# A change to a kernel

A Trainium2 kernel in raw Bass. Each change is traced through the code before it is run; then its result is given, and at the end why.

## The inputs

From the reference program:

~~~python
kernel_name = 'mk_seq_preln_d1_jaxref_r8_6383b8'
~~~

The reference program's inputs, by name, type and shape:

~~~text
L0_attn_x: float32 [8, 512, 128]
L0_attn_Wq: float32 [128, 128]
L0_attn_bq: float32 [128]
L0_attn_Wk: float32 [128, 128]
L0_attn_bk: float32 [128]
L0_attn_Wv: float32 [128, 128]
L0_attn_bv: float32 [128]
L0_attn_q_scale: float32 [8]
L0_attn_q_bias: float32 [8]
L0_attn_k_scale: float32 [8]
L0_attn_k_bias: float32 [8]
L0_attn_v_scale: float32 [8]
L0_attn_v_bias: float32 [8]
L0_attn_Wo: float32 [128, 128]
L0_attn_bo: float32 [128]
L0_ffn_w_gate: int32 [384, 128]
L0_ffn_w_up: int32 [384, 128]
L0_ffn_w_down: int32 [128, 384]
~~~

## The kernel

This version passes the check below. Parts that the changes do not touch are left out, as marked.

~~~python
import numpy as np
import concourse.bass as bass
from concourse import mybir
from contextlib import ExitStack
F32 = mybir.dt.float32
F16 = mybir.dt.float16
I32 = mybir.dt.int32
ALU = mybir.AluOpType
ACT = mybir.ActivationFunctionType
AX = mybir.AxisListType
B, S, D = 8, 512, 128
NH, HD = 16, 8
HID = 384
P = 128
NT = S // P
NF = HID // P
NG = 4
NU = NG * NT
STRIP = 32
HC = HD + 1
NO = 2
SLOTS = 4
SHIFT_SLOT = SLOTS - 1
SHIFT_UNITS = (2.0 ** 15, 2.0 ** 5, 1.0)
SHIFTS = len(SHIFT_UNITS)
LN_EPS, HEAD_EPS = 1e-5, 1e-6
W_SCALE = float(np.float32(1.0 / 127.0))
SCORE_BOUND = 60.0
RSQRT_SEED = float(0x5F3759DF)
UNIT = float(1 << 23)
BIAS = 127
TOP = 13
BOTH_EXPO = 2.0 * (2 * TOP + BIAS)
PLACES = [[(0, 0, 1, 2), (1, 0, 2, 2)], [(0, 2, 1, 1), (1, 1, 1, 1)]]
WARM_UP = 18
WARM_AGAIN = 12
STACK_DMAS = 2
PART_DMAS = sum(len(p) for p in PLACES)
SIDE = {0: ["a_v"], 1: ["a_rq"], 2: ["b_OT1", "a_rk"], 3: ["e_xT", "b_onT"], 4: ["b_Wo"], 5: ["e_q"], 6: ["e_k"],
        7: ["b_x2T"], 8: ["b_g0"], 9: ["b_u0"], 10: ["b_g1", "c_OT0"], 11: ["b_u1"],
        12: ["b_g2"], 13: ["b_u2"], 14: ["b_d0"], 15: ["b_d1"]}
BANK = {"a_v": 1, "a_rq": 2, "b_OT1": 0, "a_rk": 1, "e_xT": 0, "b_onT": 2, "b_Wo": 1, "e_q": 2, "e_k": 0, "b_x2T": 1,
        "b_g0": 2, "b_u0": 0, "b_g1": 1, "c_OT0": 2, "b_u1": 0, "b_g2": 1, "b_u2": 2, "b_d0": 0}
FIRST_SIDE = {1: ["f_xT"], 2: ["f_q"], 3: ["f_k"], 4: ["a_v"], 6: ["e_xT"], 8: ["a_rq"], 9: ["a_rk", "e_q"], 10: ["e_k"],
              11: ["c_OT0"]}
BANK.update({"f_xT": 0, "f_q": 2, "f_k": 0})
SECOND_HALVES = {"b_d1": "b_d0"}
PHASES = {"first": "face", "loop": "abce", "near": "abc", "last": "bc"}
TURNS_AHEAD = {"e": 2, "f": 1, "a": 1, "c": 0, "b": -1}
PROLOGUE = [("e_xT", -2), ("e_q", -2), ("e_k", -2), ("a_v", -1), ("a_rq", -1), ("a_rk", -1)]
def slots_of(phase):
    return FIRST_SIDE if phase == "first" else SIDE
def pieces_of(phase):
    return [p for u in range(NU) for p in slots_of(phase).get(u, [])
            if p[0] in PHASES[phase] and p not in SECOND_HALVES]
def sequence_of(piece, i):
    return i + TURNS_AHEAD[piece[0]]
def occupants_before(phase, i, piece):
    def same_bank(p):
        return BANK[p] == BANK[piece]
    own = [p for p in pieces_of(phase) if same_bank(p)]
    k = own.index(piece)
    if k:
        return [(own[k - 1], sequence_of(own[k - 1], i))]
    if phase == "first":
        p, turn = [(p, turn) for p, turn in PROLOGUE if same_bank(p)][-1]
        return [(p, sequence_of(p, turn))]
    lasts = {[p for p in pieces_of(ph) if same_bank(p)][-1]
             for ph in {"loop": ["first", "loop"], "near": ["loop"], "last": ["near"]}[phase]}
    return [(p, sequence_of(p, i - 1)) for p in sorted(lasts)]
def occupant_in_prologue(k):
    piece = PROLOGUE[k][0]
    same = [(p, turn) for p, turn in PROLOGUE[:k] if BANK[p] == BANK[piece]]
    return [(p, sequence_of(p, turn)) for p, turn in same[-1:]]
def at_least(eng, sem, value):
    if not (isinstance(value, int) and value <= 0):
        eng.wait_ge(sem, value)
def wait_apart(eng, sem, value, passed):
    at_least(eng, sem, value)
    eng.sem_inc(passed, 1)
def build(nc, x_d, Wq_d, bq_d, Wk_d, bk_d, Wv_d, bv_d, qs_d, qb_d, ks_d, kb_d, vs_d, vb_d, Wo_d, bo_d,
          wg_d, wu_d, wd_d, parts_d, out_d):
    ctx = ExitStack()
    with ctx:
        def sb(name, shape, dt=F32):
            return ctx.enter_context(nc.sbuf_tensor(name, shape, dt))
        def ps(name, shape, dt=F32):
            return ctx.enter_context(nc.psum_tensor(name, shape, dt))
        def sem(name):
            return ctx.enter_context(nc.semaphore(name))
        ident = sb("ident", [P, P])
# ... lines 92 to 107 left out
        wgT = sb("wgT", [P, NF, P])
        wuT = sb("wuT", [P, NF, P])
# ... lines 110 to 159 left out
        osb = sb("osb", [P, S])
        rinv = sb("rinv", [P, 2, NT, NG])
        on = sb("on", [P, NT, D])
# ... lines 163 to 173 left out
        x2n = sb("x2n", [P, NT, D])
        x2T = sb("x2T", [P, S])
# ... lines 176 to 179 left out
        scores = ps("scores", [P, 4, S])
        oacc = ps("oacc", [P, S])
        side = ps("side", [P, 3, S])
# ... lines 183 to 200 left out
        out_stored = sem("out_stored")
# ... lines 202 to 256 left out
        on_done = sem("on_done")
        mx_filled = sem("mx_filled")
        mx_taken = sem("mx_taken")
        mxT_filled = sem("mxT_filled")
        mx_part_done = sem("mx_part_done")
        mx_rest_done = sem("mx_rest_done")
        onT_filled = sem("onT_filled")
        onT_done = sem("onT_done")
        xbo_done = sem("xbo_done")
        Wo_filled = sem("Wo_filled")
        x2_done = sem("x2_done")
        stats2_done = sem("stats2_done")
        mv2_done = sem("mv2_done")
        ve2_done = sem("ve2_done")
        rs2_done = sem("rs2_done")
        x2n_done = sem("x2n_done")
        x2T_filled = sem("x2T_filled")
        x2T_done = sem("x2T_done")
        g_filled = sem("g_filled")
        u_filled = sem("u_filled")
        tanh_done = sem("tanh_done")
        ga_done = sem("ga_done")
        h_done = sem("h_done")
        d_filled = sem("d_filled")
        y_done = sem("y_done")
        read_out = {"xT": (xnT_done, 1, 0), "q": (qkc_done, 2, 0), "k": (qkc_done, 2, 1), "v": (vc_done, 1, 0),
                    "rq": (qkf_done, 2, 0), "rk": (qkf_done, 2, 1),
                    "onT": (onT_done, 1, 0), "Wo": (x2_done, 1, 0), "x2T": (x2T_done, 1, 0), "d0": (y_done, 1, 0)}
        read_out.update({f"OT{o}": (on_done, NO, o) for o in range(NO)})
        read_out.update({f"g{j}": (ga_done, NF, j) for j in range(NF)})
        read_out.update({f"u{j}": (h_done, NF, j) for j in range(NF)})
        x_t = x_d.rearrange("b (p t) d -> b p t d", t=NT)
        out_t = out_d.rearrange("b (p t) d -> b p t d", t=NT)
        head_vec = [qs_d, qb_d, ks_d, kb_d, vs_d, vb_d]
        N_W, N_QK_AFF, N_AUX = 3, 4, 2 + 2
        OTs = [side[:, 1, :], side[:, 0, :]]
        onTs = [scores[:, 1, :], scores[:, 2, :]]
        Wos = [scores[:, 0, :], scores[:, 3, :]]
        x2Ts = [side[:, 2, :], oacc[:, :]]
        last_gates = [scores[:, j, :] for j in range(NF)]
        last_ups = [scores[:, 3, :], side[:, 0, :], side[:, 1, :]]
        last_downs = [oacc[:, 0:D], side[:, 2, 0:D], scores[:, 0, 0:D], scores[:, 1, 0:D]]
        HALF_TILES = NT // 2
        half_cols = [slice(0, S // 2), slice(S // 2, S)]
        half_tiles = [range(0, HALF_TILES), range(HALF_TILES, NT)]
        GROUP_DMAS = 2 * SLOTS
        def own_part(eng, which, part, stack):
            if which == 0:
                eng.wait_ge((own_q_high, own_q_low)[part], 1)
            else:
                eng.wait_ge(part_done, part + 1)
            for w, slot, step, n in PLACES[part]:
                if w == which:
                    for r in range(slot, slot + step * n, step):
                        eng.dma_start(stack[r:P:SLOTS, 0, :], parts[0:STRIP, part, which, :]).then_inc(group_loaded, 16)
                    src = parts[:, part:part + 1, which, :]
                    eng.dma_start(parts_d[which, :, slot:slot + step * (n - 1) + 1:step, :],
                                  src if n == 1 else src.broadcast_to((P, n, S))).then_inc(parts_stored, 16)
        def load_second_group(eng, which, stack):
            eng.wait_ge(parts_stored, 16 * PART_DMAS)
            eng.wait_ge(shift_stored, 32)
            src = parts_d[which].rearrange("(c q) r s -> (q r) c s", c=NG)
            eng.dma_start(stack[:, 1, :], src[:, 1, :]).then_inc(stackA_loaded, 16)
        block = ctx.enter_context(nc.Block())
        @block.sync
        def _(sp):
            def load_x(b):
                if not (isinstance(b, int) and b == 0):
                    wait_apart(sp, xn_done, NT * (1 if isinstance(b, int) and b == 2 else b), passed)
                sp.dma_start(x_in[:, :, :], x_t[b, :, :, :]).then_inc(x_loaded, 16)
            def store_parts(b):
                if not (isinstance(b, int) and b == 0):
                    wait_apart(sp, stackB_loaded, 16 * STACK_DMAS * b, passed)
                for part, places in enumerate(PLACES):
                    wait_apart(sp, part_done, 2 * b + part + 1, passed)
                    for which, slot, step, n in places:
                        src = parts[:, part:part + 1, which, :]
                        sp.dma_start(parts_d[which, :, slot:slot + step * (n - 1) + 1:step, :],
                                     src if n == 1 else src.broadcast_to((P, n, S))).then_inc(parts_stored, 16)
            def load_stack(b, half, loaded):
                if isinstance(b, int) and b == 0:
                    assert half == 1
                wait_apart(sp, parts_stored, 16 * PART_DMAS * (b + 1), passed)
                if not (isinstance(b, int) and b == 0):
                    wait_apart(sp, qk_done, 2 * NU * b - (NU if half == 0 else 0), passed)
                for which, stack in ((0, qst), (1, kst)):
                    src = parts_d[which].rearrange("(c q) r s -> (q r) c s", c=NG)
                    sp.dma_start(stack[:, 2 * half:2 * half + 2, :], src[:, 2 * half:2 * half + 2, :])\
                      .then_inc(loaded, 16)
            def load_res(b):
                wait_apart(sp, xbo_done, b, passed)
                sp.dma_start(x_res[:, :, :], x_t[b, :, :, :]).then_inc(xres_loaded, 16)
            def store_out(b):
                wait_apart(sp, y_done, b + 1, passed)
                sp.dma_start(out_t[b, :, :, :], y[:, :, :]).then_inc(out_stored, 16)
            def shift_rows(i):
                sp.wait_ge(mx_part_done, SHIFTS * (i + 1))
                shifts = parts_d[0].rearrange("(h d) r s -> d r h s", d=HD)[0:SHIFTS, SHIFT_SLOT]
                for h in range(NH):
                    sp.dma_start(shifts[:, h, :].rearrange("r (t p) -> t r p", t=NT), mx_parts[NT * h:NT * (h + 1), :, :])\
                      .then_inc(maxes_stored, 16)
                sp.wait_ge(maxes_stored, 16 * NH * (i + 1))
                sp.dma_start(qst[:, :, :], parts_d[0].rearrange("(c q) r s -> (q r) c s", c=NG)).then_inc(shift_loaded, 16)
                sp.wait_ge(shift_loaded, 16 * (i + 1))
                sp.dma_start(parts_d[0, :, SHIFT_SLOT, :], shift_fill[:, 0, :]).then_inc(shift_cleared, 16)
                wait_apart(sp, shift_cleared, 16 * (i + 1), passed)
# ... lines 363 to 366 left out
            def load_affine(k, loaded):
                sp.dma_start(affine[:, k:k + 1],
                             head_vec[k].rearrange("(a d b) -> a d b", a=1, b=1).broadcast_to((NH, HD, 1)))\
                  .then_inc(loaded, 16)
# ... lines 371 to 393 left out
            def turn(i, phase):
                load_stack(i, 1, stackB_loaded)
                with sp.If(needs_max > 0):
                    shift_rows(i)
                if phase in ("first", "loop"):
                    load_x(i + 3)
                if phase != "last":
                    store_parts(i + 1)
                    load_stack(i + 1, 0, stackA_loaded)
                if phase != "first":
                    load_res(i)
                    store_out(i - 1)
            turn(0, "first")
            turn(1, "loop")
            with sp.Fori(2, B - 3) as i:
                turn(i, "loop")
            turn(B - 3, "near")
            turn(B - 2, "near")
            turn(B - 1, "last")
            store_out(B - 1)
            sp.wait_ge(out_stored, 16 * B)
            sp.wait_ge(parts_stored, 16 * PART_DMAS * B)
            with sp.If(needs_max > 0):
                sp.wait_ge(shift_cleared, 16 * B)
        @block.gpsimd
        def _(pool):
            pool.memset(ident[:, :], 0.0).then_inc(filled, 1)
            pool.memset(neg_half[:, :], -0.5).then_inc(filled, 1)
            pool.wait_ge(filled, 2)
            pool.affine_select(out=ident[:, :], in_=ident[:, :], compare_op=ALU.not_equal, fill=1.0, base=0,
                               pattern=[[-1, P]], channel_multiplier=1).then_inc(filled, 1)
            def norm_power(b, mv, ve, rs, mv_done, ve_done, rs_done, half=None):
                tiles, n = (range(NT), 0) if half is None else (half_tiles[half], half)
                ts = slice(tiles[0], tiles[-1] + 1)
                wait_apart(pool, mv_done, NT * b + tiles[-1] + 1, passed)
                pool.tensor_scalar(ve[:, ts], mv[:, ts, 1], LN_EPS, None, ALU.add).then_inc(ve_done, 1)
                pool.wait_ge(ve_done, b + 1 + n)
                pool.tensor_tensor(out=rs[:, ts], in0=ve[:, ts], in1=neg_half[:, ts], op=ALU.pow).then_inc(rs_done, 1)
            def v_squares(b):
                pool.wait_ge(vc_done, b + 1)
                pool.tensor_tensor(out=v_sq[:, :, :], in0=v_c[:, :, :], in1=v_c[:, :, :], op=ALU.mult)\
                    .then_inc(vsq_done, 1)
            def residual(b):
                pool.wait_ge(xres_loaded, 16 * (b + 1))
                at_least(pool, x2_done, b)
                pool.tensor_tensor(out=x_bo[:, :, :], in0=x_res[:, :, :],
                                   in1=bo2_row[:, :].unsqueeze(1).broadcast_to((P, NT, D)), op=ALU.add)\
                    .then_inc(xbo_done, 1)
# ... lines 442 to 450 left out
                def link(ins):
                    steps[0] += 1
                    ins.then_inc(size_step, 1)
                    pool.wait_ge(size_step, steps[0])
# ... lines 455 to 508 left out
                def link(ins):
                    steps[0] += 1
                    ins.then_inc(own_v_step, 1)
                    pool.wait_ge(own_v_step, steps[0])
# ... lines 513 to 528 left out
            def turn(i, phase):
                if "e" in PHASES[phase]:
                    norm_power(i + 2, mv1, ve1, rs1, mv1_done, ve1_done, rs1_done)
                if "a" in PHASES[phase]:
                    v_squares(i + 1)
                if "b" in PHASES[phase]:
                    residual(i - 1)
                    norm_power(i - 1, mv2, ve2, rs2, mv2_done, ve2_done, rs2_done)
# ... lines 537 to 547 left out
        def _(act):
            for k, src in enumerate((Wq_d, Wk_d, Wv_d)):
                act.dma_start(wraw[:, k, :], src).then_inc(w_loaded, 16)
            for k, src in enumerate((bq_d, bk_d, bv_d)):
                act.dma_start(wraw[:, 3 + k, :], src.rearrange("(a n) -> a n", a=1).broadcast_to((P, D)))\
                   .then_inc(b_loaded, 16)
            def floats():
                act.wait_ge(wi_loaded, 48)
                for dst, src, factor in ((wg_f, wg_i, W_SCALE), (wu_f, wu_i, W_SCALE), (wd_f, wd_i, W_SCALE / 2)):
                    act.activation(dst[:, :, :], src[:, :, :], ACT.Copy, scale=factor).then_inc(ints_floated, 1)
            def tanh(b, j, gate):
                act.wait_ge(g_filled, NF * b + j + 1)
                act.activation(th[:, j, :], gate, ACT.Tanh, scale=0.5).then_inc(tanh_done, 1)
            def copy_o(b, o):
                act.wait_ge(pv_done, NU * b + NU // NO * (o + 1))
                at_least(act, OT_filled, NO * b + o)
                act.activation(osb[:, :], oacc[:, :], ACT.Copy).then_inc(osb_done, 1)
            def square(b, w):
                act.wait_ge(qkc_done, 2 * b + w + 1)
                act.activation(qk_sq[:, w, :, :], qk_c[:, w, :, :], ACT.Square).then_inc(qksq_done, 1)
            square(0, 0)
            square(0, 1)
            act.wait_ge(vc_done, 1)
            act.activation(v_sq[:, :, :], v_c[:, :, :], ACT.Square).then_inc(vsq_done, 1)
            floats()
            for m, wT in enumerate((wgT, wuT, wdT)):
                act.wait_ge(wT_filled, m + 1)
                act.activation(wT[:, :, :], scores[:, m, 0:NF * P].rearrange("p (j d) -> p j d", j=NF), ACT.Copy)\
                   .then_inc(wT_copied, 1)
            act.wait_ge(qk_aff_done, 1)
            act.wait_ge(r_filled, 1)
            act.activation(qk_f[:, 0, :], side[:, BANK["a_rq"], :], ACT.Identity, scale=q_aff[:, 0:1], bias=q_aff[:, 1:2])\
               .then_inc(own_q_affine, 1)
            act.activation(parts[:, 0, 0, :], side[:, BANK["a_rq"], :], ACT.Identity, scale=q_aff[:, 0:1],
                           bias=q_aff[:, 1:2]).then_inc(own_q_high, 1)
            own_part(act, 1, 0, kst)
            own_part(act, 1, 1, kst)
            load_second_group(act, 1, kst)
            SQUARES_AT = {6: 0, 7: 1}
            FIRST_SQUARES_AT = {3: (1, 0), 4: (1, 1), 10: (2, 0), 11: (2, 1)}
            TANH_AT = {8: 0, 10: 1, 12: 2}
            def turn(i, phase):
                for u in range(NU):
                    kt = u % NT
                    at_least(act, pv_done, NU * i + u - NT + 1)
                    for c in range(2):
                        act.wait_ge(qk_done, 2 * NU * i + 2 * u + c + 1)
                        act.activation(probs[:, kt, 2 * c:2 * c + 2, :], scores[:, 2 * c:2 * c + 2, :], ACT.Exp)\
                           .then_inc(exp_done, 1)
                    if u == 0 and "b" in PHASES[phase]:
                        copy_o(i - 1, 1)
                    if u == NU // NO:
                        copy_o(i, 0)
                    if phase == "first" and u in FIRST_SQUARES_AT:
                        square(*FIRST_SQUARES_AT[u])
                    if phase == "loop" and u in SQUARES_AT:
                        square(i + 2, SQUARES_AT[u])
                    if "b" in PHASES[phase] and u in TANH_AT:
                        j = TANH_AT[u]
                        tanh(i - 1, j, side[:, BANK[f"b_g{j}"], :])
            turn(0, "first")
            turn(1, "loop")
            with act.Fori(2, B - 2) as i:
                turn(i, "loop")
            turn(B - 2, "near")
            turn(B - 1, "last")
            act.wait_ge(pv_done, NU * B)
            act.wait_ge(OT_filled, NO * (B - 1) + 1)
            for cols in half_cols:
                act.activation(osb[:, cols], oacc[:, cols], ACT.Copy).then_inc(osb_done, 1)
            for j in range(NF):
                tanh(B - 1, j, last_gates[j])
        @block.tensor
        def _(pe):
            pe.wait_ge(filled, 3)
            for _ in range(WARM_UP):
                pe.matmul(scores[:, 3, 0:P], ident[:, :], ident[:, :], start=True, stop=True)
            def prepare_later_weights():
                for m, w in enumerate((wg_f, wu_f, wd_f)):
                    pe.wait_ge(ints_floated, m + 1)
                    for j in range(NF):
                        last = pe.transpose(scores[:, m, j * P:(j + 1) * P], w[:, j, :], ident[:, :])
                    last.then_inc(wT_filled, 1)
            def output_bias_product():
                pe.wait_ge(small_done, 2)
                pe.matmul(oacc[:, 0:D], vb_rep[:, :], wo_raw[:, :], start=True, stop=True).then_inc(bo2_filled, 1)
            def bank_free(occupants, piece):
                for p, b in occupants:
                    if p == "a_rq" and isinstance(b, int) and b == 0:
                        pe.wait_ge(own_q_high, 1)
                    done, per_sequence, place = read_out[p[2:]]
                    at_least(pe, done, per_sequence * b + place + 1)
                return side[:, BANK[piece], :]
            def transposes(dst, src, tiles=range(NT)):
                for k, t in enumerate(tiles):
                    last = pe.transpose(dst[:, k * P:(k + 1) * P], src(t), ident[:, :])
                return last
            def strips(out, weights, moving, start=True, stop=True):
                for c in range(NG):
                    cols = slice(STRIP * c, STRIP * (c + 1))
                    last = pe.matmul(out[cols, :], weights[:, cols], moving, start=start, stop=stop)
                return last
            def piece(name, i, occupants):
                what = name[2:]
                b = sequence_of(name, i)
                bank = bank_free(occupants, SECOND_HALVES.get(name, name))
                if what == "xT":
                    pe.wait_ge(xn_done, NT * (b + 1))
                    transposes(bank, lambda t: xn[:, t, :]).then_inc(xT_filled, 1)
                elif what in ("q", "k", "v"):
                    pe.wait_ge(xnT_done, b + 1)
                    for t in range(NT):
                        last = strips(bank[:, t * D:(t + 1) * D], xnT[:, t * P:(t + 1) * P],
                                      wqkv[:, "qkv".index(what), :])
                    last.then_inc({"q": q_filled, "k": k_filled, "v": v_filled}[what], 1)
                elif what in ("rq", "rk"):
                    w = 0 if what == "rq" else 1
                    pe.wait_ge(qkn_done, 2 * b + w + 1)
                    transposes(bank, lambda t: qk_n[:, w, t, :]).then_inc(r_filled, 1)
                elif what[:2] == "OT":
                    pe.wait_ge(osb_done, NO * b + int(what[2]) + 1)
                    transposes(bank, lambda t: osb[:, t * P:(t + 1) * P]).then_inc(OT_filled, 1)
                elif what == "onT":
                    pe.wait_ge(on_done, NO * (b + 1))
                    transposes(bank, lambda t: on[:, t, :]).then_inc(onT_filled, 1)
                elif what == "Wo":
                    pe.wait_ge(onT_done, b + 1)
                    for t in range(NT):
                        last = strips(bank[:, t * D:(t + 1) * D], onT[:, t * P:(t + 1) * P], wo[:, :])
                    last.then_inc(Wo_filled, 1)
                elif what == "x2T":
                    pe.wait_ge(x2n_done, NT * (b + 1))
                    transposes(bank, lambda t: x2n[:, t, :]).then_inc(x2T_filled, 1)
                elif what[0] in "gu":
                    j = int(what[1])
                    pe.wait_ge(x2T_done, b + 1)
                    strips(bank, (wgT if what[0] == "g" else wuT)[:, j, :], x2T[:, :])\
                      .then_inc(g_filled if what[0] == "g" else u_filled, 1)
                else:
                    pe.wait_ge(h_done, NF * (b + 1))
                    half = int(what[1])
                    for t in (2 * half, 2 * half + 1):
                        for j in range(NF):
                            last = strips(bank[:, t * D:(t + 1) * D], hT[:, j, t * P:(t + 1) * P], wdT[:, j, :],
                                          start=(j == 0), stop=(j == NF - 1))
                    if half == 1:
                        last.then_inc(d_filled, 1)
            def scores_of(i, u, c):
                g, kt = u // NT, u % NT
                at_least(pe, exp_done, 2 * NU * i + 2 * u + c - 1)
                for j in (2 * c, 2 * c + 1):
                    r = slice(STRIP * j, STRIP * (j + 1))
                    last = pe.matmul(scores[:, j, :], kst[r, g, kt * P:(kt + 1) * P], qst[r, g, :],
                                     start=True, stop=True)
                last.then_inc(qk_done, 1)
            def times_v(i, n):
                g, kt = (n % NU) // NT, n % NT
                at_least(pe, exp_done, 2 * NU * i + 2 * n + 2)
                if n % NU in (0, NU // 2):
                    pe.wait_ge(vaugA_done if n % NU == 0 else vaugB_done, i + 1)
                first, last_of_half = n % (NU // NO) == 0, n % (NU // NO) == NU // NO - 1
                if first:
                    at_least(pe, osb_done, NO * i + g // 2)
                for j in range(NG):
                    last = pe.matmul(oacc[STRIP * j:STRIP * (j + 1), :], vaug[:, kt, NG * g + j, :],
                                     probs[:, kt, j, :], start=first, stop=last_of_half)
                last.then_inc(pv_done, 1)
            def row_max_scores(i):
                for h in range(NH):
                    g, j = h // NG, h % NG
                    r = slice(STRIP * j, STRIP * (j + 1))
                    for t in range(NT):
                        n = NT * h + t
                        at_least(pe, mx_taken, NH * NT * i + n - 3 if n >= 4 else NH * NT * i)
                        pe.matmul(scores[:, n % 4, :], qst[r, g, t * P:(t + 1) * P], kst[r, g, :],
                                  start=True, stop=True).then_inc(mx_filled, 1)
                wait_apart(pe, mx_taken, NH * NT * (i + 1), passed)
                pe.transpose(scores[0:NH * NT, 0, 0:P], mx[:, :, :], ident[:, :]).then_inc(mxT_filled, 1)
                pe.wait_ge(shift_loaded, 16 * (i + 1))
            for k, (name, turn_before) in enumerate(PROLOGUE):
                if k == 1:
                    pe.wait_ge(w_centred, 1)
                if name == "a_rq":
                    prepare_later_weights()
                piece(name, turn_before, occupant_in_prologue(k))
            pe.wait_ge(wT_copied, 3)
            for _ in range(WARM_AGAIN):
                pe.matmul(scores[:, 3, 0:P], ident[:, :], ident[:, :], start=True, stop=True)
            output_bias_product()
            pe.wait_ge(flag_ready, 1)
            needs_max = pe.value_load(flag[0:1, 0:1], min_val=0, max_val=1)
            def turn(i, phase):
                if phase == "first":
                    pe.wait_ge(group_loaded, 16 * GROUP_DMAS)
                else:
                    pe.wait_ge(stackA_loaded, 16 * STACK_DMAS * (i + 1))
                with pe.If(needs_max > 0):
                    if phase == "first":
                        pe.wait_ge(stackA_loaded, 16 * STACK_DMAS)
                    pe.wait_ge(stackB_loaded, 16 * STACK_DMAS * (i + 1))
                    at_least(pe, exp_done, 2 * NU * i)
                    row_max_scores(i)
                for u in range(NU):
                    if phase == "first" and u == NT:
                        pe.wait_ge(stackA_loaded, 16 * STACK_DMAS)
                    if u == NU // 2:
                        pe.wait_ge(stackB_loaded, 16 * STACK_DMAS * (i + 1))
                    todo = [p for p in slots_of(phase).get(u, []) if p[0] in PHASES[phase]]
                    scores_of(i, u, 0)
                    scores_of(i, u, 1)
                    if phase == "first" and u == 1:
                        pe.wait_ge(bo2_done, 1)
                    if u >= 1 or phase != "first":
                        times_v(i, u - 1)
                    for name in todo:
                        piece(name, i, [] if name in SECOND_HALVES else occupants_before(phase, i, name))
            turn(0, "first")
            turn(1, "loop")
            with pe.Fori(2, B - 2) as i:
                turn(i, "loop")
            turn(B - 2, "near")
            turn(B - 1, "last")
            times_v(B, -1)
            pe.wait_ge(y_done, B - 1)
            for half, tiles in enumerate(half_tiles):
                pe.wait_ge(osb_done, NO * (B - 1) + 2 + half)
                transposes(OTs[half], lambda t: osb[:, t * P:(t + 1) * P], tiles).then_inc(OT_filled, 1)
            for half, tiles in enumerate(half_tiles):
                pe.wait_ge(on_done, NO * (B - 1) + 2 + half)
                transposes(onTs[half], lambda t: on[:, t, :], tiles).then_inc(onT_filled, 1)
            for half, tiles in enumerate(half_tiles):
                pe.wait_ge(onT_done, B + half)
                for k, t in enumerate(tiles):
                    last = pe.matmul(Wos[half][:, k * D:(k + 1) * D], onT[:, t * P:(t + 1) * P], wo[:, :],
                                     start=True, stop=True)
                last.then_inc(Wo_filled, 1)
            def last_x2T(half):
                tiles = half_tiles[half]
                pe.wait_ge(x2n_done, NT * (B - 1) + tiles[-1] + 1)
                transposes(x2Ts[half], lambda t: x2n[:, t, :], tiles).then_inc(x2T_filled, 1)
            def last_products(half, banks, w, done):
                cols = half_cols[half]
                for j in range(NF):
                    last = pe.matmul(banks[j][:, cols], w[:, j, :], x2T[:, cols], start=True, stop=True)
                    if half == 1:
                        last.then_inc(done, 1)
            last_x2T(0)
            pe.wait_ge(x2T_done, B)
            last_products(0, last_gates, wgT, g_filled)
            last_x2T(1)
            last_products(0, last_ups, wuT, u_filled)
            pe.wait_ge(x2T_done, B + 1)
            last_products(1, last_gates, wgT, g_filled)
            last_products(1, last_ups, wuT, u_filled)
            for j in range(NF):
                pe.wait_ge(h_done, NF * (B - 1) + j + 1)
                for t in range(NT):
                    down = pe.matmul(last_downs[t], hT[:, j, t * P:(t + 1) * P], wdT[:, j, :],
                                     start=(j == 0), stop=(j == NF - 1))
                    if j == NF - 1:
                        down.then_inc(d_filled, 1)
        @block.vector
        def _(dve):
            def centre(rows, loaded, n, k):
                dve.wait_ge(loaded, 16 * n)
                heads = wraw[:, rows, :].rearrange("p k (h d) -> p (k h) d", d=HD)
                sums = head_sum[:, 3 * NH * k:3 * NH * (k + 1)]
                dve.reduce_sum(sums, heads, AX.X).then_inc(head_sums_done, 1)
                dve.wait_ge(head_sums_done, k + 1)
                dve.scalar_tensor_tensor(out=wqkv[:, rows, :].rearrange("p k (h d) -> p (k h) d", d=HD),
                                         in0=sums.unsqueeze(2).broadcast_to((P, 3 * NH, HD)),
                                         scalar=-1.0 / HD, in1=heads, op0=ALU.mult, op1=ALU.add).then_inc(w_centred, 1)
            def centre_weights():
                centre(slice(0, 3), w_loaded, N_W, 0)
            def centre_biases():
                centre(slice(3, 6), b_loaded, 3, 1)
            def prepare_small():
                dve.wait_ge(aux_loaded, 16 * N_AUX)
                dve.tensor_copy(vb_rep[:, :], affine[:, 5:6].broadcast_to((P, P))).then_inc(small_done, 1)
                dve.tensor_scalar(wo[:, :], wo_raw[:, :], affine[:, 4:5], None, ALU.mult).then_inc(small_done, 1)
            def output_bias():
                dve.wait_ge(bo2_filled, 1)
                dve.tensor_tensor(out=bo2_row[:, :], in0=oacc[:, 0:D], in1=bo_row[:, :], op=ALU.add)\
                   .then_inc(bo2_done, 1)
            def score_bound():
                steps = [0]
                def link(ins):
                    steps[0] += 1
                    ins.then_inc(bound_step, 1)
                    dve.wait_ge(bound_step, steps[0])
# ... lines 838 to 845 left out
                dve.tensor_scalar(flag[:, :], bnd[:, 7:8], 1.0, None, ALU.add).then_inc(flag_ready, 1)
            def norm_stats(b, src, stats, mv, src_ready, stats_done, mv_done, tiles=range(NT)):
                src_ready()
                for t in tiles:
                    dve.bn_stats(stats[:, t, :], src[:, t, :]).then_inc(stats_done, 1)
                for t in tiles:
                    wait_apart(dve, stats_done, NT * b + t + 1, passed)
                    dve.bn_aggr(mv[:, t, :], stats[:, t, :]).then_inc(mv_done, 1)
            def norm_apply(b, src, dst, mv, rs, rs_done, done, half=None):
                tiles, n = (range(NT), 0) if half is None else (half_tiles[half], half)
                dve.wait_ge(rs_done, b + 1 + n)
                for t in tiles:
                    dve.tensor_scalar(dst[:, t, :], src[:, t, :], mv[:, t, 0:1], rs[:, t:t + 1],
                                      ALU.subtract, ALU.mult).then_inc(done, 1)
            def x_source(b):
                return x_in1 if isinstance(b, int) and b == 1 else x_in
            def x_arrived(b):
                if isinstance(b, int) and b < 2:
                    dve.wait_ge((x_loaded, x1_loaded)[b], 16)
                else:
                    dve.wait_ge(x_loaded, 16 * b)
            def ln1_stats(b):
                norm_stats(b, x_source(b), stats1, mv1, lambda: x_arrived(b), stats1_done, mv1_done)
            def ln1_apply(b):
                norm_apply(b, x_source(b), xn, mv1, rs1, rs1_done, xn_done)
            def copy_xT(b):
                dve.wait_ge(xT_filled, b + 1)
                dve.tensor_copy(xnT[:, :], side[:, BANK["e_xT"], :])\
                   .then_inc(xnT_done, 1)
            def centred(b, w):
                name, sem_f = (("e_q", q_filled), ("e_k", k_filled))[w]
                dve.wait_ge(sem_f, b + 1)
                dve.tensor_tensor(out=qk_c[:, w, :, :],
                                  in0=side[:, BANK[name], :].rearrange("p (t d) -> p t d", t=NT),
                                  in1=wqkv[:, 3 + w, :].unsqueeze(1).broadcast_to((P, NT, D)), op=ALU.add)\
                   .then_inc(qkc_done, 1)
            def centred_v(b):
                dve.wait_ge(v_filled, b + 1)
                at_least(dve, vaugB_done, b)
                dve.tensor_tensor(out=v_c[:, :, :],
                                  in0=side[:, BANK["a_v"], :].rearrange("p (t d) -> p t d", t=NT),
                                  in1=wqkv[:, 5, :].unsqueeze(1).broadcast_to((P, NT, D)), op=ALU.add)\
                   .then_inc(vc_done, 1)
            def sums_v(b):
                dve.wait_ge(vsq_done, b + 1)
                dve.reduce_sum(v_sum[:, :], v_sq[:, :, :].rearrange("p t (h d) -> p (t h) d", d=HD), AX.X)\
                   .then_inc(vsum_done, 1)
                dve.wait_ge(vsum_done, b + 1)
                dve.tensor_scalar(hv[:, 2, :, :].rearrange("p t h -> p (t h)"), v_sum[:, :], 1.0 / HD, HEAD_EPS,
                                  ALU.mult, ALU.add).then_inc(hv_v_done, 1)
            def sums_qk(b):
                dve.wait_ge(qksq_done, 2 * (b + 1))
                dve.reduce_sum(qk_sum[:, :], qk_sq[:, :, :, :].rearrange("p w t (h d) -> p (w t h) d", d=HD), AX.X)\
                   .then_inc(qksum_done, 1)
                dve.wait_ge(qksum_done, b + 1)
                dve.tensor_scalar(hv[:, 0:2, :, :].rearrange("p w t h -> p (w t h)"), qk_sum[:, :], 1.0 / HD, HEAD_EPS,
                                  ALU.mult, ALU.add).then_inc(hv_done, 1)
            n_qk = 2 * NT * NH
            v_all, y_all, t_all = (z[:, :, :, :].rearrange("p w t h -> p (w t h)") for z in (hv, hy, ht))
            RUN_OF_QK = slice(0, n_qk)
            def newton_step(run, k, cols):
                def step(ins, n):
                    ins.then_inc(newton, 1)
                    dve.wait_ge(newton, 8 * run + 3 * k + n)
                v, y, t = v_all[:, cols], y_all[:, cols], t_all[:, cols]
                step(dve.tensor_tensor(out=t, in0=y, in1=y, op=ALU.mult), 1)
                step(dve.scalar_tensor_tensor(out=t, in0=t, scalar=-0.5, in1=v, op0=ALU.mult, op1=ALU.mult), 2)
                last = dve.scalar_tensor_tensor(out=y, in0=t, scalar=1.5, in1=y, op0=ALU.add, op1=ALU.mult)
                if k < 2:
                    step(last, 3)
                else:
                    last.then_inc(rsqrt_done, 1)
            def rsqrt_begin(run, cols=slice(0, n_qk + NT * NH)):
                dve.tensor_scalar(y_all[:, cols].bitcast(I32), v_all[:, cols].bitcast(I32), -0.5, RSQRT_SEED,
                                  ALU.mult, ALU.add).then_inc(seed_done, 1)
                dve.wait_ge(seed_done, run + 1)
                newton_step(run, 0, cols)
            def rsqrt_end(run, cols=slice(0, n_qk + NT * NH)):
                newton_step(run, 1, cols)
                newton_step(run, 2, cols)
            def heads_normed(b):
                dve.wait_ge(rsqrt_done, b + 1)
                for w in range(2):
                    dve.tensor_tensor(out=qk_n[:, w, :, :].rearrange("p t (h d) -> p (t h) d", d=HD),
                                      in0=qk_c[:, w, :, :].rearrange("p t (h d) -> p (t h) d", d=HD),
                                      in1=hy[:, w, :, :].rearrange("p t h -> p (t h)").unsqueeze(2)
                                      .broadcast_to((P, NT * NH, HD)), op=ALU.mult).then_inc(qkn_done, 1)
            def affined(b, w):
                name = ("a_rq", "a_rk")[w]
                dve.wait_ge(r_filled, 2 * b + w + 1)
                sc, bi = ((q_aff[:, 0:1], q_aff[:, 1:2]), (k_aff[:, 0:1], k_aff[:, 1:2]))[w]
                dve.tensor_scalar(qk_f[:, w, :], side[:, BANK[name], :], sc, bi, ALU.mult, ALU.add).then_inc(qkf_done, 1)
            def own_parts():
                dve.wait_ge(r_filled, 2)
# ... lines 940 to 951 left out
            def first_part(b):
                at_least(dve, parts_stored, 16 * PART_DMAS * b)
                if isinstance(b, int) and b == 1:
                    dve.wait_ge(group_loaded, 16 * GROUP_DMAS)
                dve.wait_ge(qkf_done, 2 * (b + 1))
                dve.tensor_copy(parts[:, 0, :, :], qk_f[:, :, :]).then_inc(part_done, 1)
            def second_part(b):
                dve.wait_ge(part_done, 2 * b + 1)
                dve.tensor_tensor(out=parts[:, 1, :, :], in0=qk_f[:, :, :], in1=parts[:, 0, :, :], op=ALU.subtract)\
                   .then_inc(part_done, 1)
# ... lines 962 to 992 left out
            def copy_onT(b):
                dve.wait_ge(onT_filled, b + 1)
                dve.tensor_copy(onT[:, :], side[:, BANK["b_onT"], :])\
                   .then_inc(onT_done, 1)
            def ln2_stats(b):
                dve.wait_ge(Wo_filled, b + 1)
                dve.wait_ge(xbo_done, b + 1)
                dve.tensor_tensor(out=x2[:, :, :], in0=side[:, BANK["b_Wo"], :].rearrange("p (t d) -> p t d", t=NT),
                                  in1=x_bo[:, :, :], op=ALU.add).then_inc(x2_done, 1)
                norm_stats(b, x2, stats2, mv2, lambda: dve.wait_ge(x2_done, b + 1), stats2_done, mv2_done)
            def ln2_apply(b):
                norm_apply(b, x2, x2n, mv2, rs2, rs2_done, x2n_done)
            def copy_x2T(b):
                dve.wait_ge(x2T_filled, b + 1)
                dve.tensor_copy(x2T[:, :], side[:, BANK["b_x2T"], :])\
                   .then_inc(x2T_done, 1)
            def silu(b, j, gate):
                dve.wait_ge(tanh_done, NF * b + j + 1)
                dve.scalar_tensor_tensor(out=ga[:, j, :], in0=th[:, j, :], scalar=1.0, in1=gate,
                                         op0=ALU.add, op1=ALU.mult)\
                   .then_inc(ga_done, 1)
            def times_up(b, j, up):
                dve.wait_ge(u_filled, NF * b + j + 1)
                dve.wait_ge(ga_done, NF * b + j + 1)
                dve.tensor_tensor(out=hT[:, j, :], in0=up, in1=ga[:, j, :], op=ALU.mult)\
                   .then_inc(h_done, 1)
            def silu_up(b, j):
                silu(b, j, side[:, BANK[f"b_g{j}"], :])
                times_up(b, j, side[:, BANK[f"b_u{j}"], :])
            def result(b):
                dve.wait_ge(d_filled, b + 1)
                at_least(dve, out_stored, 16 * b)
                dve.tensor_tensor(out=y[:, :, :], in0=side[:, BANK["b_d0"], :].rearrange("p (t d) -> p t d", t=NT),
                                  in1=x2[:, :, :], op=ALU.add).then_inc(y_done, 1)
            def row_maxima(i):
                for n in range(NH * NT):
                    dve.wait_ge(mx_filled, NH * NT * i + n + 1)
                    dve.tensor_reduce(out=mx[:, n // NT, n % NT:n % NT + 1], in_=scores[:, n % 4, :], axis=AX.X,
                                      op=ALU.max, negate=True).then_inc(mx_taken, 1)
                dve.wait_ge(mxT_filled, i + 1)
                at_least(dve, maxes_stored, 16 * NH * i)
# ... lines 1034 to 1072 left out
            def turn(i, phase):
# ... lines 1074 to 1158 left out
                if behind:
                    result(i - 1)
            turn(0, "first")
            turn(1, "loop")
            with dve.Fori(2, B - 2) as i:
# ... lines 1164 to 1168 left out
            for half in range(2):
                ts = slice(half * HALF_TILES, (half + 1) * HALF_TILES)
                o = OTs[half][:, 0:S // 2].rearrange("p (t j x) -> p t j x", t=HALF_TILES, j=NG)
                dve.wait_ge(OT_filled, lastO + 2 + half)
                for k in range(2):
# ... lines 1174 to 1176 left out
                for k in range(2):
                    h0 = NG * (2 + k)
                    last = dve.tensor_tensor(
                        out=on[:, ts, h0 * HD:(h0 + NG) * HD].rearrange("p t (j d) -> p t j d", d=HD),
                        in0=o[:, :, :, HC * k:HC * k + HD],
                        in1=rinv[:, k, ts, :].unsqueeze(3).broadcast_to((P, HALF_TILES, NG, HD)), op=ALU.mult)
                last.then_inc(on_done, 1)
            for half, cols in enumerate(half_cols):
                dve.wait_ge(onT_filled, B + half)
                dve.tensor_copy(onT[:, cols], onTs[half][:, 0:S // 2]).then_inc(onT_done, 1)
            dve.wait_ge(xbo_done, B)
            for half in range(2):
                ts = slice(half * HALF_TILES, (half + 1) * HALF_TILES)
                dve.wait_ge(Wo_filled, B + half)
                dve.tensor_tensor(out=x2[:, ts, :],
                                  in0=Wos[half][:, 0:S // 2].rearrange("p (t d) -> p t d", t=HALF_TILES),
                                  in1=x_bo[:, ts, :], op=ALU.add).then_inc(x2_done, 1)
                norm_stats(B - 1, x2, stats2, mv2, lambda: dve.wait_ge(x2_done, B + half), stats2_done, mv2_done,
                           half_tiles[half])
            for half in range(2):
                norm_apply(B - 1, x2, x2n, mv2, rs2, rs2_done, x2n_done, half)
            for half, cols in enumerate(half_cols):
                dve.wait_ge(x2T_filled, B + half)
                dve.tensor_copy(x2T[:, cols], x2Ts[half][:, 0:S // 2]).then_inc(x2T_done, 1)
            silu(B - 1, 0, last_gates[0])
            for j in range(NF):
                if j + 1 < NF:
                    silu(B - 1, j + 1, last_gates[j + 1])
                times_up(B - 1, j, last_ups[j])
            dve.wait_ge(out_stored, 16 * (B - 1))
            for t in range(NT):
                dve.wait_ge(d_filled, B + t)
                last = dve.tensor_tensor(out=y[:, t, :], in0=last_downs[t], in1=x2[:, t, :], op=ALU.add)
            last.then_inc(y_done, 1)
INPUTS = ["L0_attn_x", "L0_attn_Wq", "L0_attn_bq", "L0_attn_Wk", "L0_attn_bk", "L0_attn_Wv", "L0_attn_bv",
          "L0_attn_q_scale", "L0_attn_q_bias", "L0_attn_k_scale", "L0_attn_k_bias", "L0_attn_v_scale",
          "L0_attn_v_bias", "L0_attn_Wo", "L0_attn_bo", "L0_ffn_w_gate", "L0_ffn_w_up", "L0_ffn_w_down"]
def kernel(**inputs):
    from concourse import bacc
    from concourse.bass_utils import run_bass_kernel_spmd
    nc = bacc.Bacc("TRN2", target_bir_lowering=False, num_devices=1)
    arrays, args = {}, []
    for name in INPUTS:
        a = np.ascontiguousarray(inputs[name])
        arrays["in_" + name] = a
        args.append(nc.dram_tensor("in_" + name, a.shape, mybir.dt.from_np(a.dtype), kind="ExternalInput").ap())
    parts = nc.dram_tensor("parts_dram", (2, P, SLOTS, S), F16, kind="Internal").ap()
    out = nc.dram_tensor("out_dram", (B, S, D), F32, kind="ExternalOutput").ap()
    build(nc, *args, parts, out)
    r = run_bass_kernel_spmd(nc, [arrays], core_ids=[0])
    return r.results[0]["out_dram"]
~~~

## The check

Each version is built for the chip and then run in the instruction-level simulator with its race detector on. The run must end, and the outputs must be finite and agree with the reference within bounds. A version can fail by a data race, a semaphore race, a deadlock, NaN or inf, wrong values, a read of memory that it has not written, or a refusal by the build. The simulator fills memory that was never written with NaN and refuses most reads of bytes that still belong to an earlier tile.

## Change 1, to the kernel above

~~~diff
--- before.py
+++ after.py
@@ -34,6 +34,9 @@
 PLACES = [[(0, 0, 1, 2), (1, 0, 2, 2)], [(0, 2, 1, 1), (1, 1, 1, 1)]]
 WARM_UP = 18
 WARM_AGAIN = 12
+WARM_FIRST = 6
+WARM_UNIT = 4
+WARM_LAST = {"osb": 2, "on": 2, "x2n": 11, "x2T": 3}
 STACK_DMAS = 2
 PART_DMAS = sum(len(p) for p in PLACES)
 SIDE = {0: ["a_v"], 1: ["a_rq"], 2: ["b_OT1", "a_rk"], 3: ["e_xT", "b_onT"], 4: ["b_Wo"], 5: ["e_q"], 6: ["e_k"],
@@ -272,6 +275,7 @@
         x2n_done = sem("x2n_done")
         x2T_filled = sem("x2T_filled")
         x2T_done = sem("x2T_done")
+        last_x2T_done = sem("last_x2T_done")
         g_filled = sem("g_filled")
         u_filled = sem("u_filled")
         tanh_done = sem("tanh_done")
@@ -410,8 +414,9 @@
             turn(B - 3, "near")
             turn(B - 2, "near")
             turn(B - 1, "last")
-            store_out(B - 1)
-            sp.wait_ge(out_stored, 16 * B)
+            sp.wait_ge(y_done, B)
+            sp.dma_start(out_t[B - 1, :, 0:HALF_TILES, :], y[:, 0:HALF_TILES, :]).then_inc(out_stored, 16)
+            sp.wait_ge(out_stored, 16 * (B + 1))
             sp.wait_ge(parts_stored, 16 * PART_DMAS * B)
             with sp.If(needs_max > 0):
                 sp.wait_ge(shift_cleared, 16 * B)
@@ -615,13 +620,20 @@
             act.wait_ge(OT_filled, NO * (B - 1) + 1)
             for cols in half_cols:
                 act.activation(osb[:, cols], oacc[:, cols], ACT.Copy).then_inc(osb_done, 1)
+            for half, cols in enumerate(half_cols):
+                act.wait_ge(x2T_filled, B + half)
+                act.activation(x2T[:, cols], x2Ts[half][:, 0:S // 2], ACT.Copy).then_inc(last_x2T_done, 1)
             for j in range(NF):
                 tanh(B - 1, j, last_gates[j])
+            act.wait_ge(y_done, B + 1)
+            act.dma_start(out_t[B - 1, :, HALF_TILES:NT, :], y[:, HALF_TILES:NT, :]).then_inc(out_stored, 16)
         @block.tensor
         def _(pe):
             pe.wait_ge(filled, 3)
-            for _ in range(WARM_UP):
-                pe.matmul(scores[:, 3, 0:P], ident[:, :], ident[:, :], start=True, stop=True)
+            def keep_warm(n, out):
+                for _ in range(n):
+                    pe.matmul(out, ident[:, :], ident[:, :], start=True, stop=True)
+            keep_warm(WARM_UP, scores[:, 3, 0:P])
             def prepare_later_weights():
                 for m, w in enumerate((wg_f, wu_f, wd_f)):
                     pe.wait_ge(ints_floated, m + 1)
@@ -731,9 +743,9 @@
                     prepare_later_weights()
                 piece(name, turn_before, occupant_in_prologue(k))
             pe.wait_ge(wT_copied, 3)
-            for _ in range(WARM_AGAIN):
-                pe.matmul(scores[:, 3, 0:P], ident[:, :], ident[:, :], start=True, stop=True)
+            keep_warm(WARM_AGAIN, scores[:, 3, 0:P])
             output_bias_product()
+            keep_warm(WARM_FIRST, scores[:, 3, 0:P])
             pe.wait_ge(flag_ready, 1)
             needs_max = pe.value_load(flag[0:1, 0:1], min_val=0, max_val=1)
             def turn(i, phase):
@@ -755,6 +767,8 @@
                     todo = [p for p in slots_of(phase).get(u, []) if p[0] in PHASES[phase]]
                     scores_of(i, u, 0)
                     scores_of(i, u, 1)
+                    if phase == "first" and u == 0:
+                        keep_warm(WARM_UNIT, side[:, 0, 0:P])
                     if phase == "first" and u == 1:
                         pe.wait_ge(bo2_done, 1)
                     if u >= 1 or phase != "first":
@@ -768,10 +782,12 @@
             turn(B - 2, "near")
             turn(B - 1, "last")
             times_v(B, -1)
+            keep_warm(WARM_LAST["osb"], scores[:, 0, 0:P])
             pe.wait_ge(y_done, B - 1)
             for half, tiles in enumerate(half_tiles):
                 pe.wait_ge(osb_done, NO * (B - 1) + 2 + half)
                 transposes(OTs[half], lambda t: osb[:, t * P:(t + 1) * P], tiles).then_inc(OT_filled, 1)
+            keep_warm(WARM_LAST["on"], scores[:, 0, 0:P])
             for half, tiles in enumerate(half_tiles):
                 pe.wait_ge(on_done, NO * (B - 1) + 2 + half)
                 transposes(onTs[half], lambda t: on[:, t, :], tiles).then_inc(onT_filled, 1)
@@ -781,24 +797,26 @@
                     last = pe.matmul(Wos[half][:, k * D:(k + 1) * D], onT[:, t * P:(t + 1) * P], wo[:, :],
                                      start=True, stop=True)
                 last.then_inc(Wo_filled, 1)
-            def last_x2T(half):
-                tiles = half_tiles[half]
+            keep_warm(WARM_LAST["x2n"], scores[:, 1, 0:P])
+            for half, tiles in enumerate(half_tiles):
                 pe.wait_ge(x2n_done, NT * (B - 1) + tiles[-1] + 1)
                 transposes(x2Ts[half], lambda t: x2n[:, t, :], tiles).then_inc(x2T_filled, 1)
-            def last_products(half, banks, w, done):
+                if half == 0:
+                    keep_warm(WARM_LAST["x2T"], scores[:, 1, 0:P])
+            def last_product(bank, weights, half):
                 cols = half_cols[half]
-                for j in range(NF):
-                    last = pe.matmul(banks[j][:, cols], w[:, j, :], x2T[:, cols], start=True, stop=True)
-                    if half == 1:
-                        last.then_inc(done, 1)
-            last_x2T(0)
-            pe.wait_ge(x2T_done, B)
-            last_products(0, last_gates, wgT, g_filled)
-            last_x2T(1)
-            last_products(0, last_ups, wuT, u_filled)
-            pe.wait_ge(x2T_done, B + 1)
-            last_products(1, last_gates, wgT, g_filled)
-            last_products(1, last_ups, wuT, u_filled)
+                return pe.matmul(bank[:, cols], weights, x2T[:, cols], start=True, stop=True)
+            for j in range(NF):
+                for half in range(2):
+                    if j == 0:
+                        pe.wait_ge(last_x2T_done, half + 1)
+                    if j == 0 and half == 0:
+                        pe.wait_ge(x2_done, B + 1)
+                    last = last_product(last_gates[j], wgT[:, j, :], half)
+                last.then_inc(g_filled, 1)
+                for half in range(2):
+                    last = last_product(last_ups[j], wuT[:, j, :], half)
+                last.then_inc(u_filled, 1)
             for j in range(NF):
                 pe.wait_ge(h_done, NF * (B - 1) + j + 1)
                 for t in range(NT):
@@ -1195,19 +1213,15 @@
                            half_tiles[half])
             for half in range(2):
                 norm_apply(B - 1, x2, x2n, mv2, rs2, rs2_done, x2n_done, half)
-            for half, cols in enumerate(half_cols):
-                dve.wait_ge(x2T_filled, B + half)
-                dve.tensor_copy(x2T[:, cols], x2Ts[half][:, 0:S // 2]).then_inc(x2T_done, 1)
-            silu(B - 1, 0, last_gates[0])
             for j in range(NF):
-                if j + 1 < NF:
-                    silu(B - 1, j + 1, last_gates[j + 1])
+                silu(B - 1, j, last_gates[j])
                 times_up(B - 1, j, last_ups[j])
             dve.wait_ge(out_stored, 16 * (B - 1))
             for t in range(NT):
                 dve.wait_ge(d_filled, B + t)
                 last = dve.tensor_tensor(out=y[:, t, :], in0=last_downs[t], in1=x2[:, t, :], op=ALU.add)
-            last.then_inc(y_done, 1)
+                if t % HALF_TILES == HALF_TILES - 1:
+                    last.then_inc(y_done, 1)
 INPUTS = ["L0_attn_x", "L0_attn_Wq", "L0_attn_bq", "L0_attn_Wk", "L0_attn_bk", "L0_attn_Wv", "L0_attn_bv",
           "L0_attn_q_scale", "L0_attn_q_bias", "L0_attn_k_scale", "L0_attn_k_bias", "L0_attn_v_scale",
           "L0_attn_v_bias", "L0_attn_Wo", "L0_attn_bo", "L0_ffn_w_gate", "L0_ffn_w_up", "L0_ffn_w_down"]
~~~

### Trace

Step 1. The diff, hunk by hunk.
- Constants WARM_FIRST=6, WARM_UNIT=4, WARM_LAST (osb 2, on 2, x2n 11, x2T 3).
- New semaphore `last_x2T_done`.
- SP: `store_out(B - 1)` becomes a half store after `y_done` B; the final wait is `out_stored` 16*(B+1).
- ACT: copies `x2Ts[half]` to `x2T` before the last tanhs, and stores the second half of `y` after `y_done` B+1.
- PE: `keep_warm` helper; new warm matmuls into scores bank 3, side bank 0, scores bank 0 (twice) and scores bank 1 (twice).
- PE tail: both x2T transposes come first, then gate j and up j alternate for j=0..2, each over both halves.
- DVE tail: the x2T copies are removed; the order is now `silu(j)`, `times_up(j)`, without the lookahead; `y_done` is incremented at t=1 and t=3.

Step 2. WARM_FIRST writes scores bank 3. The preceding WARM_AGAIN writes the same bank, after `pe.wait_ge(wT_copied, 3)`, and the ACT copies read only scores banks 0 to 2. `output_bias` reads oacc. The printed lines have no reader of bank 3 here. `score_bound` is partly left out and is not guessed at.

Step 3. WARM_UNIT writes side bank 0 in turn 0, u=0, one unit before `f_xT` checks that bank. Is `e_k` of sequence 0, in bank 0, already read? Its reader is `centred(0, 1)`, which increments `qkc_done` to 2. ACT's `square(0, 1)` waits for 2, `sums_qk(0)` waits for `qksq_done` 2, and the `qk_n` products follow it. PE's prologue piece `a_rk` waits for `qkn_done` 2. PE has therefore passed the read long before the warm write, and `f_xT` follows on PE itself.

Step 4. WARM_LAST["osb"] writes scores bank 0. `times_v(B, -1)` waits for `exp_done` at 2*16*8 - 2 + 2 = 256, which is all the exps. Bank 0 has no reader left. WARM_LAST["on"] writes it again while DVE reads side banks 1 and 0; `Wos[0]` is filled later, by PE. These are clear.

Step 5. WARM_LAST["x2n"] writes scores bank 1, which held `onTs[0]`. DVE's copy of it raises `onT_done` to B=8, and PE has waited for 8 and 9 before the Wo products. DVE now reads scores banks 0 and 3. The three "x2T" warm matmuls also use bank 1, before gate 1 is written by the same engine. No overlap arises.

Step 6. ACT's x2T copy. `x2T_filled` B and B+1 come from the two halves. ACT's input banks are side 2 and oacc, and its output `x2T` was last read by PE's products for sequence B-2, issued before those transposes; matmuls complete in program order. DVE's old write of `x2T` is ordered through `x2T_done`, which PE waited for. PE waits for `last_x2T_done` 1 and 2 before the first gate uses each half. The new reads are fp32 PSUM reads by ScalarE, which is legal. No remaining printed wait needs `x2T_done` to reach B, since the `b` pieces stop at sequence B-2.

Step 7. Stores. Loop results bring `y_done` to 7; t=1 makes 8, t=3 makes 9. SP stores tiles 0 and 1 after 8, ACT tiles 2 and 3 after 9. `out_stored` is 16*7=112 after the loop stores; DVE waits for 112 before it writes `y`, and neither new store can start before that. The final 16*9=144 counts both. No wait lies between the two new stores' increments, so no ambiguous count is found.

Step 8. First products. Gate 0 goes to scores bank 0, which held `Wos[0]`; up 0 goes to bank 3, `Wos[1]`. `pe.wait_ge(x2_done, B + 1)` means 9: 7 from the loop plus two halves, so both reads are done. Gate 2 uses bank 2, formerly `onTs[1]`, free since `onT_done` 9. Ups 1 and 2 use side banks 0 and 1, free since the last `on_done` wait. `g_filled` goes 22, 23, 24 and `u_filled` likewise, matching 21 + j + 1 in the readers.

Step 9. Down products after the changed DVE order. PE runs:
`pe.wait_ge(h_done, NF * (B - 1) + j + 1)`, then for each t a matmul into `last_downs[t]`.
For j=0 the wait is `h_done` 22, met by `times_up(B - 1, 0, ...)`. The four targets are oacc, side bank 2, scores bank 0 and scores bank 1. The oacc and side 2 reads by ACT are covered by `last_x2T_done` 2. Scores bank 0 holds gate 0; tanh 0 and silu 0 precede `times_up(0)` through `tanh_done` 22 and `ga_done` 22. Three targets close.

Step 10. The fourth, t=3: `scores[:, 1, 0:D]`. This bank holds gate 1, `last_gates[1]`. Who has finished with gate 1 when `h_done` is 22? In the old DVE order the queue was silu 0, silu 1, times_up 0, silu 2, times_up 1, times_up 2, so `h_done` 22 implied silu 1 was past, and with it tanh 1. In the new order it is silu 0, times_up 0, silu 1, times_up 1, silu 2, times_up 2. `h_done` 22 comes before silu 1 starts. Silu 1 waits for `tanh_done` 23 and then reads columns 0 to 511 of bank 1 as `in1=gate`.

Step 11. Could another wait hold PE back? After the products, PE has only `h_done` 22 before the j=0 downs. It issues no wait on `ga_done` or `tanh_done`. Nor does silu 1 or tanh 1 signal anything that PE needs before `h_done` 23, which is the j=1 wait. So PE's start=True write of columns 0 to 127 of bank 1 is unordered with ACT's tanh 1 read and DVE's silu 1 read. The Trainium skill's PSUM page says that a TensorE write and a VectorE read on one bank and quadrant must be guarded by a semaphore. Here they also touch the same bytes, and the write could destroy gate 1 before its product is formed.

Step 12. The later trips: gate 2 in scores bank 2 and ups in bank 3 and side 0, 1 are not down targets. At j=1 and j=2 the downs accumulate in the same four places. The only exposed pair is t=3 of j=0 against gate 1.

Step 13. Weighing. The warm matmuls, the ACT copies and the split store are ordered by printed lines. The dropped `silu(j + 1)` lookahead removes the only ordering between gate 1's read and the reuse of its bank by `last_downs[3]`. The absence of ordering holds on every schedule. Wrong values could follow, depending on timing, but the race detector should meet the unordered pair first. The forecast is a data race on scores bank 1.

Verdict before the run: it fails with a data race (chance of passing: 4 in 100).

### Result

The version failed with a data race.

~~~text
PsumBankConflict: PSUM bank conflict (core 0): PE WRITE(scores) and the earlier Activation READ(scores) both use PSUM bank 1, partitions 0-31, and nothing orders them: the earlier instruction is Activation instruction #335 and engine PE is only synchronized with Activation instructions through #334.
Prior Instruction I-1320 : ACT Activation wait:S[g_filled]>=23 out=[dt.float32@th_set+512:[[1536, 128], [1, 512]]] in=[dt.float32@scores_set+512:[[2048, 128], [1, 512]], 0, 0.5, 0] func=ActivationFunctionType.Tanh  update:S[tanh_done]++1
Current Instruction I-4185 :  PE Matmult out=[dt.float32@scores_set+512:[[2048, 128], [1, 128]]] in=[dt.float32@wdT_set:[[384, 128], [1, 128]], dt.float32@hT_set+384:[[1536, 128], [1, 128]]] start_tensor_calc=True stop_tensor_calc=False tile_size=(128, 128) tile_position=(0, 0) 
~~~

## Trying a fix

Steps 10 and 11 found it: I-4185 is the j=0, t=3 down product, and I-1320 (#335) is tanh 1, unsignalled when `h_done` reaches 22. Bank 3 holds up 0, whose reader that wait already covers, so moving the target there needs no new wait.

~~~diff
--- before.py
+++ after.py
@@ -300,5 +300,5 @@
         last_gates = [scores[:, j, :] for j in range(NF)]
         last_ups = [scores[:, 3, :], side[:, 0, :], side[:, 1, :]]
-        last_downs = [oacc[:, 0:D], side[:, 2, 0:D], scores[:, 0, 0:D], scores[:, 1, 0:D]]
+        last_downs = [oacc[:, 0:D], side[:, 2, 0:D], scores[:, 0, 0:D], scores[:, 3, 0:D]]
         HALF_TILES = NT // 2
         half_cols = [slice(0, S // 2), slice(S // 2, S)]
~~~

`times_up(B - 1, 0, ...)` is the last reader of scores bank 3 and raises `h_done` to 22, which PE awaits before the first down product. Bank 1 then stays with gate 1, and no gate or up is written after the downs begin. No count changes, and DVE takes the new target through `last_downs`. A later fault could still hide in the split `y` stores, but `out_stored` adds up to 144. Chance of passing: 93 in 100.

The patched version passed the check.

The run confirms that the new target clears the check; the patched version was not run on a chip. It cures the fault: the fourth down product goes to bank 3, whose last reader before it is the `times_up` that `h_done` 22 reports. No wait is added and no part of the change is given up. The warm matmuls, ACT copies and split store passed together, so none is proven alone.

## Why change 1 failed

The rule that decides the case is the one on the Trainium skill's PSUM page: guard by bank and quadrant with a semaphore. In the passing kernel the DVE loop ran silu 1 before `times_up` 0, so `h_done` 22 implied that tanh 1 and silu 1 were done. By that page a chip would be exposed too: a collision error and wrong reads if the accesses overlap, or a gate already overwritten.

The trace in hindsight. The forecast of a data race was right. Steps 9 to 11 decided it and hold. Step 11 names both readers that were left unordered; the message reports the tanh. The pass of the patched version agrees with steps 2 to 8 on the warm matmuls, ACT copies and split store, in the simulator. Step 2 set aside the left-out lines of `score_bound`; the verdict did not rest on them.

To carry over. When instructions that access PSUM banks are reordered, recheck every bank that is reused behind a semaphore they raise: list which accesses each count still implies, on every engine that uses the bank, before another engine accesses the same quadrant of it.
